# A change to a kernel

A Trainium2 kernel in raw Bass. Each change is traced through the code before it is run; then its result is given, and at the end why.

## The inputs

From the reference program:

~~~python
kernel_name = 'mk_gnn_resnorm_d2_gnn_r32_673f43'
_drawn_inputs = setup_inputs
def setup_inputs(seed: int=0):
    np.random.seed(seed)
    _w = jnp.asarray
    def _rec_inputs():
        import jax
        import jax.numpy as jnp
        _gk = jax.random.key(seed)
        x = 0.5001 + 0.2887 * jax.random.normal(jax.random.fold_in(_gk, 1), (3125, 128), jnp.float32)
        _s = jax.random.randint(jax.random.fold_in(_gk, 2), (50000,), 0, 3125, jnp.int32)
        _d = jax.random.randint(jax.random.fold_in(_gk, 3), (50000,), 0, 3125, jnp.int32)
        _loop = jnp.arange(3125, dtype=jnp.int32)
        src = jnp.concatenate([_s, _d, _loop])
        dst = jnp.concatenate([_d, _s, _loop])
        _o = jnp.argsort(dst, stable=True)
        src = src[_o]
        dst = dst[_o]
        edge_type_9 = jax.random.randint(jax.random.fold_in(_gk, 12), (103125,), 0, 9, jnp.int32)
        return (x, src, dst, edge_type_9)
    x, src, dst, edge_type_9 = _rec_inputs()
    def _L0_gnn_setup():
        import jax, jax.numpy as jnp
        import numpy as np
        N_NODES = 50000
        HIDDEN = 128
        N_REL = 9
        N_LAYERS = 3
        N_EDGES = 18750
        key = jax.random.key(seed)
        k1, k2, k3, k4, k5 = jax.random.split(key, 5)
        edge_index = jax.random.randint(k1, (2, N_EDGES), 0, N_NODES, dtype=jnp.int64 if jax.config.jax_enable_x64 else jnp.int32)
        edge_type = jax.random.randint(k2, (N_EDGES,), 0, N_REL, dtype=edge_index.dtype)
        embeddings = jax.random.uniform(k3, (N_NODES, HIDDEN), dtype=jnp.float32)
        weights = jax.random.uniform(k4, (N_LAYERS, N_REL, HIDDEN, HIDDEN), dtype=jnp.float32)
        biases = jax.random.uniform(k5, (N_LAYERS, N_REL, HIDDEN), dtype=jnp.float32)
        return {'edge_index': edge_index, 'edge_type': edge_type, 'embeddings': embeddings, 'weights': weights, 'biases': biases}
    _L0_gnn_all = _L0_gnn_setup()
    _L0_gnn_in = {k: v for k, v in _L0_gnn_all.items() if k in ('weights', 'biases')}
    del _L0_gnn_all
    def _L1_gnn_setup():
        import jax, jax.numpy as jnp
        import numpy as np
        N_NODES = 1250
        N_EDGES = 20000
        D_FEAT = 128
        key = jax.random.key(seed)
        k1, k2, k3, k4 = jax.random.split(key, 4)
        x = jax.random.normal(k1, (N_NODES, D_FEAT), dtype=jnp.float32)
        beta = jax.random.uniform(k2, (1,), dtype=jnp.float32)
        row = jax.random.randint(k3, (N_EDGES,), 0, N_NODES)
        col = (row + 1 + jax.random.randint(k4, (N_EDGES,), 0, N_NODES - 1)) % N_NODES
        edge_index = jnp.stack([row, col]).astype(jnp.int64)
        return {'x': x, 'beta': beta, 'edge_index': edge_index}
    _L1_gnn_all = _L1_gnn_setup()
    _L1_gnn_in = {k: v for k, v in _L1_gnn_all.items() if k in ('beta',)}
    del _L1_gnn_all
    return {'x': x, 'src': src, 'dst': dst, 'edge_type_9': edge_type_9, 'L0_gnn_weights': _L0_gnn_in['weights'], 'L0_gnn_biases': _L0_gnn_in['biases'], 'L1_gnn_beta': _L1_gnn_in['beta']}
def setup_inputs(seed=0):
    import zlib
    import numpy as np
    out = dict(_drawn_inputs(seed))
    spreads = {}
    factors = {}
    for name, (base, spread) in spreads.items():
        noise = np.random.default_rng([zlib.crc32(name.encode()), seed]).standard_normal(out[name].shape)
        drawn = base * np.exp(spread * noise) if base else spread * noise
        out[name] = jnp.asarray(drawn.astype(out[name].dtype))
    for name, factor in factors.items():
        out[name] = (out[name] * factor).astype(out[name].dtype)
    return out
~~~

## The kernel

This version passes the check below. Parts that the changes do not touch are left out, as marked.

~~~python
from contextlib import ExitStack
import concourse.bass as bass
from concourse import mybir
F32 = mybir.dt.float32
BF16 = mybir.dt.bfloat16
F16 = mybir.dt.float16
I32 = mybir.dt.int32
I16 = mybir.dt.int16
ALU = mybir.AluOpType
ACT = mybir.ActivationFunctionType
AX = mybir.AxisListType
P = 128
U = 8
HALF = 4
RB = 102
GR = 62
BODY = 24
PAIRS = 8
SLOTS = 4
BIG = 1.0e30
EPS = 1e-05
X0 = 6
KR = 28
KS = 14
ROW_BIT = 15
DIGIT = 11
ROW = 12
WHOLE = 1023
def gnn_program(nc, x, src, dst, edge_type, weights, biases, beta, out):
    N, D = x.shape
    E = src.shape[0]
    L, R = weights.shape[0], weights.shape[1]
    NB = -(-N // P)
    NP = NB * P
    LAST = N - (NB - 1) * P
    RF = R * D
    ET = -(-E // (P * U)) * U
    FULL = E // ET
    REST = E - FULL * ET
    assert D == P and FULL == P - 1
    MB = -(-N // RB)
    NK = MB + 1
    PAD_ROW = MB * RB
    NT = -(-((E + MB * (P - 1)) // P) // BODY) * BODY
    TURNS = NT // BODY
    KW = NT + BODY
    GT = -(-E // P)
    LAP = MB - 1
    ROUNDS = GT // GR
    assert GT + LAP <= NT and ROUNDS * GR == GT and GR >= LAP + BODY and NT % PAIRS == 0 and PAIRS % SLOTS == 0
    SLOT_SHIFT = 16
    SLOT_MUL = -(-(1 << SLOT_SHIFT) // GR)
    assert GT * SLOT_MUL < 1 << 24 and all(t * SLOT_MUL >> SLOT_SHIFT == t // GR for t in range(GT))
    HN = -(-MB // SLOTS)
    TC = -(-NT // P)
    PW = P + 32
    SLO = [max(0, P * c - 32) for c in range(TC)]
    SHI = [min(GT, P * c + P) for c in range(TC)]
    assert LAP <= 32
    CP = 332
    CA = 64
    WARM = 24
    FIRST_X = 8
    EP = ET - CP
    HW = NT // 2
    ROW_SHIFT = 19
    ROW_MUL = -(-(1 << ROW_SHIFT) // RB)
    BLOCK_SHIFT = 10
    NINTH_SHIFT = 13
    NINTH_MUL = -(-(1 << NINTH_SHIFT) // R)
    JB = 5
    JOINT_MUL = -(-(1 << BLOCK_SHIFT) // JB)
# ... lines 73 to 78 left out
    G3 = 3 * D
    XC = RF // G3
    XU = 5
    XB = 3
    XQ = NB * XC
    assert NB % XU == 0 and RF % G3 == 0
    XN = NB // XU
    BANKS = -(-NP // 512)
    assert BANKS == 7
    WIDTH = [min(512, NP - 512 * c) for c in range(BANKS)]
    EARLY = NB // XU - 1
    BLOCKS = [range(XU * k, XU * k + XU) for k in range(EARLY)]
    LATE_BLOCKS = range(XU * EARLY, NB)
    REACH = [P * XU * (k + 1) // RB + 1 if P * XU * (k + 1) % RB else P * XU * (k + 1) // RB for k in range(EARLY)]
    GROUPS = [range(REACH[k - 1] if k else 0, REACH[k]) for k in range(EARLY)]
    CUT = P * XU * EARLY // RB
    LATE_GROUPS, AGAIN_GROUPS = range(CUT, MB), range(0, CUT)
    AGAIN_BLOCKS = range(0, XU * EARLY)
    AT_TURN = [-(-(REACH[k] * NT // MB + BODY) // BODY) for k in range(EARLY)]
    PIECES = [1] * (NB - 1) + [XC]
    PAIR_BANKS, ALL_BANKS = (6, 7), (5, 6, 7)
    EARLY_STORES = [EARLY + PIECES[b] for b in LATE_BLOCKS]
    ALL_STORES = [EARLY + n for n in EARLY_STORES]
    assert AT_TURN[-1] < TURNS and all(a < b for a, b in zip(AT_TURN, AT_TURN[1:]))
    STORE_AT = {}
# ... lines 104 to 107 left out
    CG = NB // JB
    CW = JB * RB
    assert CG <= 8 - XB and CW <= 512 and SLOTS * D <= 512
    CB = 10
    CR = 5
    CTURNS = -(-NT // CB)
    CQ = CTURNS * CB
    QUIET = {TURNS * l + i for l in range(L) for i in (0, TURNS - 1)} - {0}
    CELLS_IN = [n for n in range(L * TURNS) if n not in QUIET]
    assert CTURNS <= len(CELLS_IN) and CELLS_IN[CTURNS - 1] < L * TURNS - 8
    CELLS_IN = {n: k for k, n in enumerate(CELLS_IN[0:CTURNS])}
    LAST_USE = NT - SLOTS
    assert GT + LAP <= LAST_USE
    assert CB % CR == 0 and CQ + CR < KW
    PARTS = [[] for _ in range(BODY)]
    for n in range(CG * CB):
        PARTS[n * BODY // (CG * CB)].append((n // CG, n % CG))
    BL = 3
    SC = BL * P
    CHUNKS = -(-NB // BL)
    SB = [min(BL, NB - BL * c) for c in range(CHUNKS)]
    SR = [min(P, MB * RB - P * (BL * c + n - 1)) for c, n in enumerate(SB)]
    SW = [P * (n - 1) + w for n, w in zip(SB, SR)]
    SK = CHUNKS * NB
    JL = 5
    SLICES = SK // JL
    VW = D + 1
    assert NB % JL == 0 and SC <= 512 and BL * VW <= 512 and SR[-1] >= LAST
    assert all(w == P for w in SR[:-1]) and SB[-1] == 1
    TO_TURN, TO_TOP, TO_SHIFT, LEAD = 2, 3, 5, NB + 7
    TO_PV, TO_OUT = LEAD + 2, LEAD + 4
    RING = 38
    assert RING >= TO_PV + 2
    table = nc.dram_tensor("scattered_edges", (P * NT, 1), I32, kind="Internal").ap()
    xts = [nc.dram_tensor("x_of_type", (R * NP, D), F32, kind="Internal").ap()]
    xts += [nc.dram_tensor(f"x_of_type_in_layer{l}", (R * NP, D), F32, kind="Internal").ap() for l in range(1, L)]
    counts = nc.dram_tensor("edge_counts", (NB, P, NP), F32, kind="Internal").ap()
    bias_parts = nc.dram_tensor("first_bias_in_parts", (3, RF), BF16, kind="Internal").ap()
    absent = nc.dram_tensor("edge_absent", (NB, P, NP), BF16, kind="Internal").ap()
    with ExitStack() as ctx:
        def sb(name, shape, dt=F32):
            return ctx.enter_context(nc.sbuf_tensor(name, shape, dt))
        def sem(name):
            return ctx.enter_context(nc.semaphore(name))
        nodes = sb("nodes", [P, NB, D + 1])
        wsb = sb("wsb", [P, L * R, D])
        bias = sb("bias", [P, L * RF])
        hB = sb("hB", [P, NP])
        ident = sb("ident", [P, P])
        negi = sb("negi", [P, P], BF16)
        diag = sb("diag", [P, 3 * P], BF16)
        zerob = sb("zerob", [P, 512], BF16)
# ... lines 160 to 170 left out
        betab = sb("betab", [P, 1])
# ... lines 172 to 184 left out
        REGION = 26900
        region = sb("region", [P, REGION])
        used = [0]
        def part(words, dt=F32):
            a = region[:, used[0]:used[0] + words]
            used[0] += words
            assert used[0] <= REGION, used[0]
            return a if dt == F32 else a.bitcast(dt)
        HALF_ET = ET // 2
        RAISE = float(1 << 17)
        assert NK == 32 and NT * P < 1 << 17 and HALF_ET <= 512 and max(CP, EP) <= 512
        eq = part(NK * ET // 2, BF16).rearrange("p (b t) -> p b t", b=NK)
        counted, summed = part(ET), part(ET)
        base_i, digit_i = part(ET, I32), part(ET, I32)
        base_h = part(ET // 2, F16)
        choose = part(NK * P // 2, F16).rearrange("p (b m) -> p b m", b=NK)
        raised, ltri_up = part(P), part(P // 2, BF16)
        unit_cols = part(48, BF16)
        twice, chosen, tot_diag = part(NK), part(NK), part(NK)
        bias_s, bias_d = part(D), part(D)
        bias_x = [part(D // 2, BF16) for _ in range(3)]
        used[0] = MB * D
        cols = part(EP * 4)
        oh_q = part(KR * P, F16).rearrange("p (u d q) -> p u d q", u=KR, d=2)
# ... lines 209 to 212 left out
        HALF_TURNS = CTURNS // 2
# ... lines 214 to 221 left out
        pos, posi, word = key1[:, 0:ET], blkt[:, 0:ET], key2[:, 0:ET].bitcast(I32)
        most = max(CP, EP)
        best = (pos, rowf[:, 0:ET])
        bias_t, ones_3 = bias[0:3, 0:RF // 2].bitcast(BF16), bias[0:3, RF // 2:RF // 2 + P // 2].bitcast(BF16)
        tmps = (blk[:, 0:most], wide[:, 0:most], rowf[:, 0:most], tab[:, 0:most].bitcast(F32))
        srci, dsti, typei = key1[:, 0:ET].bitcast(I32), key2[:, 0:ET].bitcast(I32), b7[:, 0:ET]
        used[0] = 0
# ... lines 229 to 256 left out
        x0 = [x0st[:, q, :] for q in range(X0 - 2)] + [spare[:, 0:G3], spare[:, G3:2 * G3]]
        iota_r = iota_w[:, 0:RB]
        ps = ctx.enter_context(nc.psum_tensor("ps", [P, 8, 512], F32))
# ... lines 260 to 262 left out
        s_edges = sem("s_edges")
        s_const = sem("s_const")
        s_pool = sem("s_pool")
        s_bias = sem("s_bias")
        s_parts = sem("s_parts")
        s_later = sem("s_later")
        s_choose = sem("s_choose")
        s_eq = sem("s_eq")
        s_bk = sem("s_bk")
# ... lines 272 to 278 left out
        s_x0c = sem("s_x0c")
        s_x0m = sem("s_x0m")
        s_x0e = sem("s_x0e")
        s_x0d = [sem(f"s_x0d{u}") for u in range(X0)]
# ... lines 283 to 325 left out
        s_res = sem("s_res")
        s_out = sem("s_out")
        marks = {}
        UNITS, CONSTANTS, BIAS_PARTS = 16, 21, 26
        block = ctx.enter_context(nc.Block())
        def values_of(eng, a, k, most, n, least=0):
            return nc.values_load_multi_w_load_instructions(
                a[0:1, bass.ds(k * n, n)], engines=[eng.engine], min_val=least, max_val=most)[1]
        def sums_at(k):
            return nc.values_load_multi_w_load_instructions(
                blkt[0:1, bass.ds(k * SLOTS, SLOTS)], engines=[mybir.EngineType.DVE], min_val=0, max_val=(MB - 1) * D,
                skip_runtime_bounds_check_because="blkt holds D times a group from 0 to MB - 1, made in this program")[1]
        def steps_at(k):
            both = nc.values_load_multi_w_load_instructions(
                steps_of[0:1, k, 0:PAIRS + PAIRS // SLOTS], engines=[mybir.EngineType.PE], min_val=0, max_val=(GR - 1) * D,
                skip_runtime_bounds_check_because="steps_of holds D times a tile's number modulo GR, and tiles due from 1 "
                                                  "to GT, made in this program")[1]
            return both[0:PAIRS], both[PAIRS:]
        def banks_at(k):
            return nc.values_load_multi_w_load_instructions(
                banks_due[k // HALF_TURNS][0:1, k % HALF_TURNS, :], engines=[mybir.EngineType.PE], min_val=0, max_val=CG * MB,
                skip_runtime_bounds_check_because="banks_due holds CG times a group's number from 1 to MB, made in this "
                                                  "program")[1]
        def reg_wait(eng, s, value):
            eng.wait_ge(s, value)
            eng.nop(nofuse=True)
        @block.vector
        def _(dve):
            steps = [0]
            def step(ins, mark=None):
                steps[0] += 1
                ins.then_inc(s_d, 1)
                dve.wait_ge(s_d, steps[0])
                if mark:
                    marks[mark] = steps[0]
# ... lines 361 to 375 left out
            for b in range(NK):
                nc_.tensor_scalar(eq[:, b, :], keyb, float(b), None, ALU.is_equal).then_inc(s_eq, 1)
            step(nc_.tensor_scalar(posi, posi, float(MB - 1), -float(RB), ALU.min, ALU.mult))
            step(nc_.tensor_tensor(posi, srci, posi, ALU.add))
# ... lines 380 to 382 left out
                                          op0=ALU.mult, op1=ALU.add))
            step(nc_.tensor_scalar(word, word, 1.0, None, ALU.add))
            tot, til, te, ts, off = (sm[:, i, :] for i in range(4, 9))
            H = 2 * NK
            dve.wait_ge(s_pool, CONSTANTS)
            dve.wait_ge(s_t, 1)
            nc_.tensor_copy(counted[0:H, 0:HALF_ET], ps[0:H, 0, 0:HALF_ET])
# ... lines 390 to 408 left out
            step(nc_.tensor_tensor_reduce(out=sm[0:H, 9, :], in0=twice[0:H, :], in1=off[0:H, :], scale=1.0, scalar=0.0,
                                          op0=ALU.mult, op1=ALU.add, accum_out=basecol[0:H, 0:1]))
            step(nc_.tensor_scalar(base_i[0:H, :], counted[0:H, :], basecol[0:H, 0:1], None, ALU.add))
            nc_.tensor_scalar(digit_i[0:NK, :], base_i[0:NK, :], DIGIT, None, ALU.arith_shift_right)
            step(nc_.tensor_scalar(digit_i[NK:H, :], base_i[NK:H, :], (1 << DIGIT) - 1, None, ALU.bitwise_and))
            step(nc_.tensor_copy(base_h[0:H, :], digit_i[0:H, :]), "bases")
            def place(lo, n, first):
                for b in range(NK):
                    k = first + b
                    a, made = best[b % 2][:, lo:lo + n], ps[:, b % 2, 0:n]
                    dve.wait_ge(s_bk, k + 1)
                    if b < 2:
                        nc_.tensor_copy(a, made).then_inc(s_bm, 1)
                    else:
                        dve.wait_ge(s_bm, k - 1)
                        nc_.tensor_tensor(a, a, made, ALU.max).then_inc(s_bm, 1)
                dve.wait_ge(s_bm, first + NK)
                step(nc_.tensor_tensor(pos[:, lo:lo + n], pos[:, lo:lo + n], best[1][:, lo:lo + n], ALU.max))
                step(nc_.tensor_scalar(posi[:, lo:lo + n], pos[:, lo:lo + n], -RAISE, None, ALU.add))
            def cells(lo, hi, mark):
                ti, tj = (t.bitcast(I32)[:, lo:hi] for t in tmps[0:2])
                step(nc_.tensor_scalar(ti, posi[:, lo:hi], P - 1, None, ALU.bitwise_and))
                step(nc_.tensor_scalar(tj, posi[:, lo:hi], 7, None, ALU.arith_shift_right))
                nc_.tensor_copy(pay[:, lo:hi, 0], word[:, lo:hi])
                step(nc_.scalar_tensor_tensor(out=pay[:, lo:hi, 1], in0=ti, scalar=float(NT), in1=tj,
                                              op0=ALU.mult, op1=ALU.add), mark)
            place(0, CA, 0)
            cells(0, CA, "first_cells")
            place(CA, CP - CA, NK)
            cells(CA, CP, "cells")
            place(CP, EP, 2 * NK)
            late = sm[:, 10, :]
            step(nc_.tensor_tensor(late, ts, smi[:, 2, :], ALU.subtract))
            step(nc_.tensor_tensor(tot[:, 0:MB], late[:, 1:NK], late[:, 0:MB], ALU.subtract))
# ... lines 443 to 455 left out
            past_t = gix[:, 0:NT].bitcast(F32)
            step(nc_.tensor_scalar(past_t, iota_s, endcol[:, 0:1], None, ALU.is_ge), "past")
            dve.wait_ge(s_fill, 16)
            dve.wait_ge(s_later, 32)
            parts = [t.bitcast(I32)[:, 0:EP] for t in tmps]
            nc_.tensor_scalar(parts[0], posi[:, CP:ET], P - 1, None, ALU.bitwise_and)
            nc_.tensor_scalar(parts[1], posi[:, CP:ET], 7, None, ALU.arith_shift_right)
# ... lines 463 to 468 left out
            def halves(n):
                return slice(n * HW, (n + 1) * HW)
# ... lines 471 to 503 left out
                    w = min(P, NT - P * c)
                    nc_.tensor_scalar(pick[0:w, c, 0:SHI[c] - SLO[c]], iota_s[0:w, SLO[c]:SHI[c]], tilecol[0:w, c:c + 1],
                                      None, ALU.is_equal)
            MIDWAY = range(8, 8 + 2 * (13 + TC), 2)
            for t in range(EP):
                k = t % KR
                q, c = (cols[:, 4 * t + n:4 * t + n + 1] for n in range(2))
# ... lines 511 to 527 left out
            def load_lanes(l):
                dve.wait_ge(s_ln, 1 + l)
            def one_hot(t):
                ins = nc_.tensor_scalar(oh[:, t % U, 0:RB], iota_r, rowf[:, t % NT:t % NT + 1], None, ALU.is_equal)
                if t % SLOTS == SLOTS - 1:
                    ins.then_inc(s_oh, 1)
            def cell_hots(q):
                nc_.tensor_scalar(cl[:, q % CR, :], lane_h, key1[:, q:q + 1], None, ALU.is_equal)
                nc_.tensor_scalar(cr[:, q % CR, :], lane_h[:, 0:CW], key2[:, q:q + 1], None, ALU.is_equal).then_inc(s_co, 1)
# ... lines 537 to 595 left out
            def take_turned(groups, banks, relu=True):
                for j, g in enumerate(range(groups[0], groups[-1] + 1, SLOTS)):
                    lo, hi = g * RB, min(g + SLOTS, groups[-1] + 1) * RB
                    dve.wait_ge(s_tn, turned[0] + 1)
                    summed = ps[:, banks[j % len(banks)], 0:hi - lo]
                    if relu:
                        ins = nc_.tensor_scalar(hB[:, lo:hi], summed, 0.0, None, ALU.max)
                    else:
                        ins = nc_.tensor_copy(hB[:, lo:hi], summed)
                    ins.then_inc(s_feat, 1)
                    turned[0] += 1
# ... lines 607 to 638 left out
            def moments(z, b):
                return nc_.bn_stats(stats[:, b, :], z[:, b, 0:D])
            def gather_moments():
                for b in range(NB):
                    ins = nc_.bn_aggr(mv[:, b, :], stats[:, b, :])
                step(ins)
# ... lines 645 to 671 left out
            def keep_max(a):
                c, j = divmod(a, NB)
                w = SW[c]
                dve.wait_ge(s_ev, a + 1)
                best = run[:, c % 2, 0:w]
                if j == 0:
                    nc_.tensor_copy(best, ring[:, a % RING, 0:w]).then_inc(s_mx, 1)
                else:
                    dve.wait_ge(s_mx, a)
                    nc_.tensor_tensor(best, best, ring[:, a % RING, 0:w], ALU.max).then_inc(s_mx, 1)
            def find_top(c):
                n, w = SB[c], SR[c]
                wide_ = P if n > 1 else w
                dve.wait_ge(s_tr, c + 1)
                step(nc_.tensor_reduce(top[0:w, BL * c:BL * c + n],
                                       ps[0:w, 6, 0:n * P].rearrange("p (b m) -> p b m", b=n),
                                       AX.X, ALU.max, negate=True))
                nc_.tensor_tensor(spread[0:w, 0:n * wide_].rearrange("p (b m) -> p b m", b=n),
                                  ident[0:w, 0:wide_].unsqueeze(1).to_broadcast([w, n, wide_]),
                                  top[0:w, BL * c:BL * c + n].unsqueeze(2).to_broadcast([w, n, wide_]),
                                  ALU.mult).then_inc(s_dg, 1)
            def shifted(b):
                c, j = divmod(b, NB)
                if j == 0:
                    dve.wait_ge(s_sh, c + 1)
                s_ = ring[:, b % RING, 0:SW[c]]
                nc_.tensor_tensor(s_, s_, shift[:, c % 2, 0:SW[c]], ALU.add).then_inc(s_bs, 1)
            def weighted(b):
                c, j = divmod(b, NB)
                k = b // JL
                if b % JL == 0:
                    dve.wait_ge(s_cl[k % 3], 16 * (k // 3 + 1))
                dve.wait_ge(s_be, b + 1)
                e = ring[:, b % RING, 0:SW[c]]
                nc_.scalar_tensor_tensor(out=e, in0=e, scalar=1.0, in1=ct[:, k % 3, j % JL, 0:SW[c]],
                                         op0=ALU.min, op1=ALU.mult).then_inc(s_bw, 1)
            outs = [0]
            def sums_of(c):
                return ps[0:SR[c], 4 + c % 2, 0:SB[c] * VW].rearrange("p (t w) -> p t w", w=VW)
# ... lines 711 to 739 left out
            FULL_C = CHUNKS - 1
# ... lines 741 to 753 left out
            def normed(b, w=P):
                return nc_.tensor_scalar(fin[0:w, b, :], fin[0:w, b, :], mv[0:w, b, 0:1], mv[0:w, b, 1:2],
                                         ALU.subtract, ALU.mult)
            NF = BL * FULL_C
# ... lines 758 to 781 left out
        def _(sp):
            sp.wait_ge(s_d, marks["cleared"])
            for a, t in ((src, srci), (dst, dsti), (edge_type, typei)):
                for lo, hi in ((0, 112), (112, FULL)):
                    sp.dma_start(t[lo:hi, :], a[lo * ET:hi * ET].rearrange("(p t) -> p t", t=ET)).then_inc(s_edges, 16)
                sp.dma_start(t[FULL:P, 0:REST], a[FULL * ET:E].rearrange("(p t) -> p t", p=1)).then_inc(s_edges, 16)
            sp.dma_start(bias_s[0:R, :], biases[0]).then_inc(s_bias, 16)
            sp.dma_start(nodes[:, 0:NB - 1, 0:D],
                         x[0:(NB - 1) * P, :].rearrange("(b p) d -> p b d", p=P)).then_inc(s_const, 16)
            sp.dma_start(nodes[0:LAST, NB - 1, 0:D], x[(NB - 1) * P:N, :]).then_inc(s_const, 16)
            sp.dma_start(nodes[LAST:P, NB - 1, 0:D], x[0:P - LAST, :]).then_inc(s_const, 16)
            sp.dma_start(wsb[:, :, :], weights.rearrange("l r e f -> e (l r) f")).then_inc(s_const, 16)
            sp.wait_ge(s_pool, BIAS_PARTS)
            for n in range(3):
                sp.dma_start(bias_parts[n].rearrange("(r d) -> r d", r=R), bias_x[n][0:R, :]).then_inc(s_parts, 16)
            sp.wait_ge(s_parts, 48)
            sp.dma_start(bias_t, bias_parts).then_inc(s_parts, 16)
            sp.dma_start(bias[:, RF:L * RF],
                         biases[1:L].rearrange("l r f -> (l r f)").partition_broadcast(P)).then_inc(s_later, 16)
            sp.dma_start(betab[:, :], beta.partition_broadcast(P)).then_inc(s_later, 16)
            sp.wait_ge(s_d, marks["filler"])
            cells = table.rearrange("(p t) w -> p (t w)", p=P)
            sp.dma_start(cells, tab[:, 0:NT]).then_inc(s_fill, 16)
            xv = [a.rearrange("(n r) d -> n r d", r=R) for a in xts]
            for q in range(NB * XC):
                b, c = q // XC, q % XC
                sp.wait_ge(s_x0e, q + 1)
                sp.dma_start(xv[0][b * P:(b + 1) * P, 3 * c:3 * c + 3, :],
                             x0[q % X0].rearrange("p (r d) -> p r d", r=3)).then_inc(s_x0d[q % X0], 16)
            sp.wait_ge(s_d, marks["columns"])
            sp.wait_ge(s_scat, 16 * CP)
            sp.dma_start(tab[:, 0:NT], cells).then_inc(s_srt, 16)
            given = [0]
            def store(l, b, cond=None):
                types = R // PIECES[b]
                for lo in range(0, R, types):
                    given[0] += XC // PIECES[b]
                    sp.wait_ge(s_xe, given[0])
                    sp.dma_start(xv[l][b * P:(b + 1) * P, lo:lo + types, :],
                                 xst[:, b % XU, lo * D:(lo + types) * D].rearrange("p (r d) -> p r d", r=types),
                                 cond=cond).then_inc(s_xd[b % XU], 16)
            def pass_on(l):
                for t in range(GT):
                    sp.wait_ge(s_g[t % GR], 16 * (ROUNDS * l + t // GR + 1))
                    sp.sem_inc(s_seq, 1)
                    if l < L - 1 and t in STORE_AT:
                        store(l + 1, STORE_AT[t])
# ... lines 829 to 840 left out
            def load_absent(k):
                if k >= 3:
                    sp.wait_ge(s_pa, JL * (k - 2))
                c, n = divmod(k, NB // JL)
                sp.dma_start(mk[:, k % 3, :, 0:SW[c]],
                             absent[JL * n:JL * n + JL, :, SC * c:SC * c + SW[c]].rearrange("j p m -> p j m"),
                             ).then_inc(s_mk[k % 3], 16)
            def load_counts(k):
                if k >= 3:
                    sp.wait_ge(s_bw, JL * (k - 2))
                c, n = divmod(k, NB // JL)
                sp.dma_start(ct[:, k % 3, :, 0:SW[c]],
                             counts[JL * n:JL * n + JL, :, SC * c:SC * c + SW[c]].rearrange("j p m -> p j m"),
                             ).then_inc(s_cl[k % 3], 16)
# ... lines 855 to 873 left out
        def _(pool):
# ... lines 875 to 893 left out
            nc_.tensor_scalar(negi[:, :], ident[:, :], -1.0, None, ALU.mult).then_inc(s_pool, 1)
            nc_.tensor_copy(diag[:, P:2 * P], ident[:, :]).then_inc(s_pool, 1)
            pool.wait_ge(s_pool, 12)
            done = [12]
            def finished(ins):
                done[0] += 1
                ins.then_inc(s_pool, 1)
                pool.wait_ge(s_pool, done[0])
            finished(nc_.memset(unit_cols[:, :], 0.0))
            for n in (NK - 1, 2 * NK - 1):
                finished(nc_.memset(unit_cols[:, n:n + 1], 1.0))
            finished(nc_.memset(ones_3, 1.0))
            assert done[0] == UNITS
            finished(nc_.tensor_tensor(twice[0:2 * NK, :], ident[0:2 * NK, 0:NK], ident[0:2 * NK, NK:2 * NK], ALU.add))
            finished(nc_.tensor_scalar(chosen[0:NK, :], twice[0:NK, :], float(1 << DIGIT), None, ALU.mult))
            finished(nc_.tensor_copy(chosen[NK:2 * NK, :], twice[NK:2 * NK, :]))
            finished(nc_.tensor_scalar(raised[:, :], ident[:, :], RAISE, None, ALU.mult))
            finished(nc_.tensor_tensor(ltri_up[:, :], raised[:, :], ltri, ALU.add))
            assert done[0] == CONSTANTS
            pool.wait_ge(s_bias, 16)
            finished(nc_.tensor_copy(bias_x[0][0:R, :], bias_s[0:R, :]))
            finished(nc_.tensor_tensor(bias_d[0:R, :], bias_s[0:R, :], bias_x[0][0:R, :], ALU.subtract))
            finished(nc_.tensor_copy(bias_x[1][0:R, :], bias_d[0:R, :]))
            finished(nc_.tensor_tensor(bias_d[0:R, :], bias_d[0:R, :], bias_x[1][0:R, :], ALU.subtract))
            finished(nc_.tensor_copy(bias_x[2][0:R, :], bias_d[0:R, :]))
            assert done[0] == BIAS_PARTS
            pool.wait_ge(s_fill, 16)
            pool.wait_ge(s_d, marks["first_cells"])
            for t in range(CP):
                if t == CA:
                    pool.wait_ge(s_d, marks["cells"])
                pool.indirect_dma_start(
                    out=table, out_offset=bass.IndirectOffsetOnAxis(ap=pay[:, t, 1:2], axis=0),
# ... lines 927 to 932 left out
            for l in range(L):
# ... lines 934 to 936 left out
                for t in range(GT):
                    last = t + SLOTS - 1 - GR + LAP
                    if t % SLOTS == 0 and t + SLOTS - 1 >= GR:
                        pool.wait_ge(s_used, NT // SLOTS * l + last // SLOTS + 1)
                    pool.indirect_dma_start(
                        out=grow[:, t % GR * D:(t % GR + 1) * D], out_offset=None, in_=xts[l],
                        in_offset=bass.IndirectOffsetOnAxis(ap=gix[:, t:t + 1], axis=0),
                    ).then_inc(s_g[t % GR], 16)
        @block.tensor
        def _(pe):
            pe.wait_ge(s_d, marks["zeros"])
            for n in range(WARM):
                pe.matmul(ps[:, 7, :], zerob[:, 0:P], zerob[:, :], start=True, stop=True)
            pe.wait_ge(s_pool, UNITS)
            for b in range(NK):
                pe.wait_ge(s_eq, b + 1)
                for n in range(2):
                    mm = pe.matmul(ps[0:2 * NK, n, 0:HALF_ET], unit_cols[:, NK - 1 - b:3 * NK - 1 - b],
                                   eq[:, b, n * HALF_ET:(n + 1) * HALF_ET], start=b == 0, stop=b == NK - 1)
            mm.then_inc(s_t, 1)
            def bucket(lo, n, b, k):
                if k >= 2:
                    pe.wait_ge(s_bm, k - 1)
                pe.matmul(ps[:, b % 2, 0:n], ltri_up[:, :], eq[:, b, lo:lo + n], start=True, stop=False)
                pe.matmul(ps[:, b % 2, 0:n], choose[0:2 * NK, b, :], base_h[0:2 * NK, lo:lo + n],
                          start=False, stop=True).then_inc(s_bk, 1)
            def turn_nodes(c):
                if c >= 2:
                    pe.wait_ge(s_x0c, c - 1)
                for b in range(4 * c, min(4 * c + 4, NB)):
                    mm = pe.transpose(ps[:, 2 + c % 2, (b % 4) * P:(b % 4 + 1) * P], nodes[:, b, 0:D], ident[:, :])
                mm.then_inc(s_x0t, 1)
            def first_x(q):
                b, c = divmod(q, XC)
                if c == 0 and b % 4 == 0 and b // 4 + 1 < BANKS:
                    turn_nodes(b // 4 + 1)
                if c == 0:
                    pe.wait_ge(s_x0c, b // 4 + 1)
                if q >= 4:
                    pe.wait_ge(s_x0e, q - 3)
                pe.matmul(ps[:, 4 + q % 4, 0:G3], ones_3, bias_t[:, c * G3:(c + 1) * G3],
                          start=True, stop=False)
                pe.matmul(ps[:, 4 + q % 4, 0:G3], hB[:, b * P:(b + 1) * P],
                          wsb[:, 3 * c:3 * c + 3, :].rearrange("p r d -> p (r d)"),
                          start=False, stop=True).then_inc(s_x0m, 1)
            pe.wait_ge(s_const, 64)
            turn_nodes(0)
            pe.wait_ge(s_parts, 64)
            for q in range(2):
                first_x(q)
            pe.wait_ge(s_d, marks["counts"])
            pe.matmul(ps[:, 0, 0:NK], ones[0:NK, :], tot_diag[0:NK, :], start=True, stop=True).then_inc(s_t, 1)
            for q in range(2, FIRST_X):
                first_x(q)
            pe.wait_ge(s_d, marks["bases"])
            pe.wait_ge(s_pool, CONSTANTS)
            pe.wait_ge(s_choose, 1)
            for b in range(NK):
                bucket(0, CA, b, b)
            for b in range(NK):
                bucket(CA, CP - CA, b, NK + b)
                if b % 2:
                    first_x(FIRST_X + b // 2)
            for b in range(NK):
                bucket(CP, EP, b, 2 * NK + b)
                if b % 2:
                    first_x(FIRST_X + NK // 2 + b // 2)
            for q in range(FIRST_X + NK, NB * XC):
                first_x(q)
            pe.wait_ge(s_x0e, NB * XC)
            pe.wait_ge(s_d, marks["past"])
            past_t = gix[:, 0:NT].bitcast(F32)
# ... lines 1009 to 1019 left out
            def turn(source, ready=None):
                for b in range(NB):
                    if ready and b % 4 == 0:
                        ready(b // 4)
                    mm = pe.transpose(ps[:, b // 4, (b % 4) * P:(b % 4 + 1) * P], source(b), ident[:, :])
                    if b % 4 == 3 or b == NB - 1:
                        mm.then_inc(s_t, 1)
# ... lines 1027 to 1090 left out
            def turn_steps():
                for b in range(CG):
                    mm = pe.transpose(ps[:, 5, RB + b * P // 2:RB + (b + 1) * P // 2].bitcast(BF16),
                                      steps_down[:, b * P:(b + 1) * P].bitcast(BF16), diag[:, P:2 * P])
                mm.then_inc(s_ln, 1)
# ... lines 1096 to 1111 left out
            def make_x(l, blocks, banks):
                first = made[0]
                for j, (b, c) in enumerate((b, c) for b in blocks for c in range(XC)):
                    if j >= len(banks):
                        pe.wait_ge(s_xe, first + j - len(banks) + 1)
                    pe.matmul(ps[:, banks[j % len(banks)], 0:G3], hB[:, b * P:(b + 1) * P],
                              wsb[:, l * R + 3 * c:l * R + 3 * c + 3, :].rearrange("p r d -> p (r d)"),
                              start=True, stop=True).then_inc(s_xm, 1)
                    made[0] += 1
# ... lines 1121 to 1156 left out
            def turn_max(c):
                w = SR[c]
                pe.wait_ge(s_mx, NB * (c + 1))
                for t in range(SB[c]):
                    mm = pe.transpose(ps[0:w, 6, t * P:(t + 1) * P], run[:, c % 2, t * P:t * P + w], ident[:, :])
                mm.then_inc(s_tr, 1)
            def spread_max(c):
                pe.wait_ge(s_dg, c + 1)
                pe.matmul(ps[:, 7, 0:SW[c]], ones[0:SR[c], :], spread[0:SR[c], 0:SW[c]],
                          start=True, stop=True).then_inc(s_rp, 1)
# ... lines 1167 to 1190 left out
        def _(act):
            def copy_turned(c):
                act.wait_ge(s_x0t, c + 1)
                n = min(4, NB - 4 * c)
                act.copy(hB[:, 4 * c * P:(4 * c + n) * P], ps[:, 2 + c % 2, 0:n * P]).then_inc(s_x0c, 1)
            act.wait_ge(s_pool, CONSTANTS - 2)
            act.copy(choose[0:2 * NK, :, :],
                     chosen[0:2 * NK, :].unsqueeze(2).to_broadcast([2 * NK, NK, P])).then_inc(s_choose, 1)
            copy_turned(0)
            for q in range(NB * XC):
                if q % (4 * XC) == 0 and q // (4 * XC) + 1 < BANKS:
                    copy_turned(q // (4 * XC) + 1)
                act.wait_ge(s_x0m, q + 1)
                if q >= X0:
                    act.wait_ge(s_x0d[q % X0], 16 * (q // X0))
                act.copy(x0[q % X0], ps[:, 4 + q % 4, 0:G3]).then_inc(s_x0e, 1)
            for t in range(EP):
                k = t % KR
                act.wait_ge(s_hot, t + 1)
# ... lines 1210 to 1223 left out
            def refill(c, b):
                at = {b * RB // P: P + b * RB % P, b * RB // P + 1: b * RB % P}
                own = [j for j in range(c * JB, (c + 1) * JB) if j in at and (at[j] >= P or at[j] > P - RB)]
                runs = [(c * JB, (c + 1) * JB)]
                if own:
                    runs = [(lo, hi) for lo, hi in ((c * JB, own[0]), (own[-1] + 1, (c + 1) * JB)) if lo < hi]
                for lo, hi in runs:
                    ins = act.copy(ps[:, c, (lo - c * JB) * RB:(hi - c * JB) * RB], zerob[:, 0:(hi - lo) * RB])
                for j in own:
                    ins = act.copy(ps[:, c, (j - c * JB) * RB:(j - c * JB + 1) * RB], diag[:, at[j]:at[j] + RB])
                ins.then_inc(s_cz, 1)
# ... lines 1235 to 1282 left out
            NF = BL * (CHUNKS - 1)
# ... lines 1284 to 1287 left out
_INS = ['x', 'src', 'dst', 'edge_type_9', 'L0_gnn_weights', 'L0_gnn_biases', 'L1_gnn_beta']
def kernel(**inputs):
# ... lines 1290 to 1295 left out
    for name in _INS:
        a = _np.ascontiguousarray(inputs[name])
        arrays[f"in_{name}_dram"] = a
        args.append(nc.dram_tensor(f"in_{name}_dram", a.shape, _mybir.dt.from_np(a.dtype), kind="ExternalInput").ap())
    n, d = inputs['x'].shape
    args.append(nc.dram_tensor("out_0_dram", (n, d), _mybir.dt.float32, kind="ExternalOutput").ap())
# ... lines 1302 to 1305 left out
~~~

## The check

Each version is built for the chip and then run in the instruction-level simulator with its race detector on. The run must end, and the outputs must be finite and agree with the reference within bounds. A version can fail by a data race, a semaphore race, a deadlock, NaN or inf, wrong values, a read of memory that it has not written, or a refusal by the build. The simulator fills memory that was never written with NaN and refuses most reads of bytes that still belong to an earlier tile. The race detector takes semaphore waits and drains, with what follows from them, as order. Queue order serves between TensorE's matmuls and transposes, except in the row-tile case below; on another engine it does not order a compute instruction's write after an earlier compute instruction's read, whatever the distance. It also counts as data races, when nothing orders them, two engines on one PSUM bank and 32-partition quadrant, reads included; two matmuls from different row tiles of one tiling mode into one bank and quadrant; and two Pool instructions in which different Q7 cores both read or both write the same 16 partitions, the cores being counted from each operand's start partition. A wait on an engine's compute instruction covers its earlier compute instructions. Most reads of SBUF or PSUM bytes last written under another tensor's name are refused, padding included.

## Change 1, to the kernel above

~~~diff
--- before.py
+++ after.py
@@ -59,8 +59,9 @@
     assert LAP <= 32
     CP = 332
     CA = 64
-    WARM = 24
-    FIRST_X = 8
+    WARM, WARM_COUNTS, WARM_PLAN = 24, 10, 12
+    FIRST_X = 4
+    SIXTH = 6
     EP = ET - CP
     HW = NT // 2
     ROW_SHIFT = 19
@@ -142,7 +143,6 @@
     xts = [nc.dram_tensor("x_of_type", (R * NP, D), F32, kind="Internal").ap()]
     xts += [nc.dram_tensor(f"x_of_type_in_layer{l}", (R * NP, D), F32, kind="Internal").ap() for l in range(1, L)]
     counts = nc.dram_tensor("edge_counts", (NB, P, NP), F32, kind="Internal").ap()
-    bias_parts = nc.dram_tensor("first_bias_in_parts", (3, RF), BF16, kind="Internal").ap()
     absent = nc.dram_tensor("edge_absent", (NB, P, NP), BF16, kind="Internal").ap()
     with ExitStack() as ctx:
         def sb(name, shape, dt=F32):
@@ -196,13 +196,11 @@
         eq = part(NK * ET // 2, BF16).rearrange("p (b t) -> p b t", b=NK)
         counted, summed = part(ET), part(ET)
         base_i, digit_i = part(ET, I32), part(ET, I32)
-        base_h = part(ET // 2, F16)
-        choose = part(NK * P // 2, F16).rearrange("p (b m) -> p b m", b=NK)
+        base_h = part(ET // 2, BF16)
+        choose = part(NK * P // 2, BF16).rearrange("p (b m) -> p b m", b=NK)
         raised, ltri_up = part(P), part(P // 2, BF16)
-        unit_cols = part(48, BF16)
+        unit_cols = part(64, BF16)
         twice, chosen, tot_diag = part(NK), part(NK), part(NK)
-        bias_s, bias_d = part(D), part(D)
-        bias_x = [part(D // 2, BF16) for _ in range(3)]
         used[0] = MB * D
         cols = part(EP * 4)
         oh_q = part(KR * P, F16).rearrange("p (u d q) -> p u d q", u=KR, d=2)
@@ -222,7 +220,6 @@
         pos, posi, word = key1[:, 0:ET], blkt[:, 0:ET], key2[:, 0:ET].bitcast(I32)
         most = max(CP, EP)
         best = (pos, rowf[:, 0:ET])
-        bias_t, ones_3 = bias[0:3, 0:RF // 2].bitcast(BF16), bias[0:3, RF // 2:RF // 2 + P // 2].bitcast(BF16)
         tmps = (blk[:, 0:most], wide[:, 0:most], rowf[:, 0:most], tab[:, 0:most].bitcast(F32))
         srci, dsti, typei = key1[:, 0:ET].bitcast(I32), key2[:, 0:ET].bitcast(I32), b7[:, 0:ET]
         used[0] = 0
@@ -263,9 +260,6 @@
         s_edges = sem("s_edges")
         s_const = sem("s_const")
         s_pool = sem("s_pool")
-        s_bias = sem("s_bias")
-        s_parts = sem("s_parts")
-        s_later = sem("s_later")
         s_choose = sem("s_choose")
         s_eq = sem("s_eq")
         s_bk = sem("s_bk")
@@ -326,7 +320,7 @@
         s_res = sem("s_res")
         s_out = sem("s_out")
         marks = {}
-        UNITS, CONSTANTS, BIAS_PARTS = 16, 21, 26
+        UNITS, CONSTANTS = 16, 23
         block = ctx.enter_context(nc.Block())
         def values_of(eng, a, k, most, n, least=0):
             return nc.values_load_multi_w_load_instructions(
@@ -383,7 +377,7 @@
                                           op0=ALU.mult, op1=ALU.add))
             step(nc_.tensor_scalar(word, word, 1.0, None, ALU.add))
             tot, til, te, ts, off = (sm[:, i, :] for i in range(4, 9))
-            H = 2 * NK
+            H = 3 * NK
             dve.wait_ge(s_pool, CONSTANTS)
             dve.wait_ge(s_t, 1)
             nc_.tensor_copy(counted[0:H, 0:HALF_ET], ps[0:H, 0, 0:HALF_ET])
@@ -409,10 +403,21 @@
             step(nc_.tensor_tensor_reduce(out=sm[0:H, 9, :], in0=twice[0:H, :], in1=off[0:H, :], scale=1.0, scalar=0.0,
                                           op0=ALU.mult, op1=ALU.add, accum_out=basecol[0:H, 0:1]))
             step(nc_.tensor_scalar(base_i[0:H, :], counted[0:H, :], basecol[0:H, 0:1], None, ALU.add))
-            nc_.tensor_scalar(digit_i[0:NK, :], base_i[0:NK, :], DIGIT, None, ALU.arith_shift_right)
-            step(nc_.tensor_scalar(digit_i[NK:H, :], base_i[NK:H, :], (1 << DIGIT) - 1, None, ALU.bitwise_and))
+            nc_.tensor_scalar(digit_i[0:NK, :], base_i[0:NK, :], 2 * SIXTH, None, ALU.arith_shift_right)
+            nc_.tensor_scalar(digit_i[NK:2 * NK, :], base_i[NK:2 * NK, :], SIXTH, (1 << SIXTH) - 1,
+                              ALU.arith_shift_right, ALU.bitwise_and)
+            step(nc_.tensor_scalar(digit_i[2 * NK:H, :], base_i[2 * NK:H, :], (1 << SIXTH) - 1, None, ALU.bitwise_and))
             step(nc_.tensor_copy(base_h[0:H, :], digit_i[0:H, :]), "bases")
-            def place(lo, n, first):
+            def add_first(q):
+                c = q % XC
+                if q == 0:
+                    dve.wait_ge(s_const, 96)
+                dve.wait_ge(s_x0m, q + 1)
+                if q >= X0:
+                    dve.wait_ge(s_x0d[q % X0], 16 * (q // X0))
+                nc_.tensor_tensor(x0[q % X0], ps[:, 4 + q % 4, 0:G3], bias[:, c * G3:(c + 1) * G3],
+                                  ALU.add).then_inc(s_x0e, 1)
+            def place(lo, n, first, products=None):
                 for b in range(NK):
                     k = first + b
                     a, made = best[b % 2][:, lo:lo + n], ps[:, b % 2, 0:n]
@@ -422,6 +427,9 @@
                     else:
                         dve.wait_ge(s_bm, k - 1)
                         nc_.tensor_tensor(a, a, made, ALU.max).then_inc(s_bm, 1)
+                    if products is not None and b % 4 == 3:
+                        for q in range(2):
+                            add_first(products + b // 4 * 2 + q)
                 dve.wait_ge(s_bm, first + NK)
                 step(nc_.tensor_tensor(pos[:, lo:lo + n], pos[:, lo:lo + n], best[1][:, lo:lo + n], ALU.max))
                 step(nc_.tensor_scalar(posi[:, lo:lo + n], pos[:, lo:lo + n], -RAISE, None, ALU.add))
@@ -434,9 +442,11 @@
                                               op0=ALU.mult, op1=ALU.add), mark)
             place(0, CA, 0)
             cells(0, CA, "first_cells")
-            place(CA, CP - CA, NK)
+            for q in range(FIRST_X):
+                add_first(q)
+            place(CA, CP - CA, NK, FIRST_X)
             cells(CA, CP, "cells")
-            place(CP, EP, 2 * NK)
+            place(CP, EP, 2 * NK, FIRST_X + NK // 2)
             late = sm[:, 10, :]
             step(nc_.tensor_tensor(late, ts, smi[:, 2, :], ALU.subtract))
             step(nc_.tensor_tensor(tot[:, 0:MB], late[:, 1:NK], late[:, 0:MB], ALU.subtract))
@@ -456,7 +466,6 @@
             past_t = gix[:, 0:NT].bitcast(F32)
             step(nc_.tensor_scalar(past_t, iota_s, endcol[:, 0:1], None, ALU.is_ge), "past")
             dve.wait_ge(s_fill, 16)
-            dve.wait_ge(s_later, 32)
             parts = [t.bitcast(I32)[:, 0:EP] for t in tmps]
             nc_.tensor_scalar(parts[0], posi[:, CP:ET], P - 1, None, ALU.bitwise_and)
             nc_.tensor_scalar(parts[1], posi[:, CP:ET], 7, None, ALU.arith_shift_right)
@@ -504,6 +513,8 @@
                     w = min(P, NT - P * c)
                     nc_.tensor_scalar(pick[0:w, c, 0:SHI[c] - SLO[c]], iota_s[0:w, SLO[c]:SHI[c]], tilecol[0:w, c:c + 1],
                                       None, ALU.is_equal)
+            for q in range(FIRST_X + NK, NB * XC):
+                add_first(q)
             MIDWAY = range(8, 8 + 2 * (13 + TC), 2)
             for t in range(EP):
                 k = t % KR
@@ -785,20 +796,13 @@
                 for lo, hi in ((0, 112), (112, FULL)):
                     sp.dma_start(t[lo:hi, :], a[lo * ET:hi * ET].rearrange("(p t) -> p t", t=ET)).then_inc(s_edges, 16)
                 sp.dma_start(t[FULL:P, 0:REST], a[FULL * ET:E].rearrange("(p t) -> p t", p=1)).then_inc(s_edges, 16)
-            sp.dma_start(bias_s[0:R, :], biases[0]).then_inc(s_bias, 16)
             sp.dma_start(nodes[:, 0:NB - 1, 0:D],
                          x[0:(NB - 1) * P, :].rearrange("(b p) d -> p b d", p=P)).then_inc(s_const, 16)
             sp.dma_start(nodes[0:LAST, NB - 1, 0:D], x[(NB - 1) * P:N, :]).then_inc(s_const, 16)
             sp.dma_start(nodes[LAST:P, NB - 1, 0:D], x[0:P - LAST, :]).then_inc(s_const, 16)
             sp.dma_start(wsb[:, :, :], weights.rearrange("l r e f -> e (l r) f")).then_inc(s_const, 16)
-            sp.wait_ge(s_pool, BIAS_PARTS)
-            for n in range(3):
-                sp.dma_start(bias_parts[n].rearrange("(r d) -> r d", r=R), bias_x[n][0:R, :]).then_inc(s_parts, 16)
-            sp.wait_ge(s_parts, 48)
-            sp.dma_start(bias_t, bias_parts).then_inc(s_parts, 16)
-            sp.dma_start(bias[:, RF:L * RF],
-                         biases[1:L].rearrange("l r f -> (l r f)").partition_broadcast(P)).then_inc(s_later, 16)
-            sp.dma_start(betab[:, :], beta.partition_broadcast(P)).then_inc(s_later, 16)
+            sp.dma_start(bias[:, :], biases.rearrange("l r f -> (l r f)").partition_broadcast(P)).then_inc(s_const, 16)
+            sp.dma_start(betab[:, :], beta.partition_broadcast(P)).then_inc(s_const, 16)
             sp.wait_ge(s_d, marks["filler"])
             cells = table.rearrange("(p t) w -> p (t w)", p=P)
             sp.dma_start(cells, tab[:, 0:NT]).then_inc(s_fill, 16)
@@ -900,23 +904,18 @@
                 ins.then_inc(s_pool, 1)
                 pool.wait_ge(s_pool, done[0])
             finished(nc_.memset(unit_cols[:, :], 0.0))
-            for n in (NK - 1, 2 * NK - 1):
+            for n in (NK - 1, 2 * NK - 1, 3 * NK - 1):
                 finished(nc_.memset(unit_cols[:, n:n + 1], 1.0))
-            finished(nc_.memset(ones_3, 1.0))
             assert done[0] == UNITS
-            finished(nc_.tensor_tensor(twice[0:2 * NK, :], ident[0:2 * NK, 0:NK], ident[0:2 * NK, NK:2 * NK], ALU.add))
-            finished(nc_.tensor_scalar(chosen[0:NK, :], twice[0:NK, :], float(1 << DIGIT), None, ALU.mult))
-            finished(nc_.tensor_copy(chosen[NK:2 * NK, :], twice[NK:2 * NK, :]))
+            H = 3 * NK
+            finished(nc_.tensor_tensor(twice[0:H, :], ident[0:H, 0:NK], ident[0:H, NK:2 * NK], ALU.add))
+            finished(nc_.tensor_tensor(twice[0:H, :], twice[0:H, :], ident[0:H, 2 * NK:H], ALU.add))
+            for n in range(3):
+                finished(nc_.tensor_scalar(chosen[n * NK:(n + 1) * NK, :], twice[n * NK:(n + 1) * NK, :],
+                                           float(1 << SIXTH * (2 - n)), None, ALU.mult))
             finished(nc_.tensor_scalar(raised[:, :], ident[:, :], RAISE, None, ALU.mult))
             finished(nc_.tensor_tensor(ltri_up[:, :], raised[:, :], ltri, ALU.add))
             assert done[0] == CONSTANTS
-            pool.wait_ge(s_bias, 16)
-            finished(nc_.tensor_copy(bias_x[0][0:R, :], bias_s[0:R, :]))
-            finished(nc_.tensor_tensor(bias_d[0:R, :], bias_s[0:R, :], bias_x[0][0:R, :], ALU.subtract))
-            finished(nc_.tensor_copy(bias_x[1][0:R, :], bias_d[0:R, :]))
-            finished(nc_.tensor_tensor(bias_d[0:R, :], bias_d[0:R, :], bias_x[1][0:R, :], ALU.subtract))
-            finished(nc_.tensor_copy(bias_x[2][0:R, :], bias_d[0:R, :]))
-            assert done[0] == BIAS_PARTS
             pool.wait_ge(s_fill, 16)
             pool.wait_ge(s_d, marks["first_cells"])
             for t in range(CP):
@@ -944,21 +943,23 @@
                     ).then_inc(s_g[t % GR], 16)
         @block.tensor
         def _(pe):
+            def keep_warm(n):
+                for _ in range(n):
+                    pe.matmul(ps[:, 3, :], zerob[:, 0:P], zerob[:, :], start=True, stop=True)
             pe.wait_ge(s_d, marks["zeros"])
-            for n in range(WARM):
-                pe.matmul(ps[:, 7, :], zerob[:, 0:P], zerob[:, :], start=True, stop=True)
+            keep_warm(WARM)
             pe.wait_ge(s_pool, UNITS)
             for b in range(NK):
                 pe.wait_ge(s_eq, b + 1)
                 for n in range(2):
-                    mm = pe.matmul(ps[0:2 * NK, n, 0:HALF_ET], unit_cols[:, NK - 1 - b:3 * NK - 1 - b],
+                    mm = pe.matmul(ps[0:3 * NK, n, 0:HALF_ET], unit_cols[:, NK - 1 - b:4 * NK - 1 - b],
                                    eq[:, b, n * HALF_ET:(n + 1) * HALF_ET], start=b == 0, stop=b == NK - 1)
             mm.then_inc(s_t, 1)
             def bucket(lo, n, b, k):
                 if k >= 2:
                     pe.wait_ge(s_bm, k - 1)
                 pe.matmul(ps[:, b % 2, 0:n], ltri_up[:, :], eq[:, b, lo:lo + n], start=True, stop=False)
-                pe.matmul(ps[:, b % 2, 0:n], choose[0:2 * NK, b, :], base_h[0:2 * NK, lo:lo + n],
+                pe.matmul(ps[:, b % 2, 0:n], choose[0:3 * NK, b, :], base_h[0:3 * NK, lo:lo + n],
                           start=False, stop=True).then_inc(s_bk, 1)
             def turn_nodes(c):
                 if c >= 2:
@@ -974,33 +975,29 @@
                     pe.wait_ge(s_x0c, b // 4 + 1)
                 if q >= 4:
                     pe.wait_ge(s_x0e, q - 3)
-                pe.matmul(ps[:, 4 + q % 4, 0:G3], ones_3, bias_t[:, c * G3:(c + 1) * G3],
-                          start=True, stop=False)
                 pe.matmul(ps[:, 4 + q % 4, 0:G3], hB[:, b * P:(b + 1) * P],
                           wsb[:, 3 * c:3 * c + 3, :].rearrange("p r d -> p (r d)"),
-                          start=False, stop=True).then_inc(s_x0m, 1)
+                          start=True, stop=True).then_inc(s_x0m, 1)
+            keep_warm(WARM_COUNTS)
             pe.wait_ge(s_const, 64)
             turn_nodes(0)
-            pe.wait_ge(s_parts, 64)
-            for q in range(2):
-                first_x(q)
             pe.wait_ge(s_d, marks["counts"])
             pe.matmul(ps[:, 0, 0:NK], ones[0:NK, :], tot_diag[0:NK, :], start=True, stop=True).then_inc(s_t, 1)
-            for q in range(2, FIRST_X):
+            for q in range(FIRST_X):
                 first_x(q)
+            pe.wait_ge(s_x0c, 2)
+            keep_warm(WARM_PLAN)
             pe.wait_ge(s_d, marks["bases"])
             pe.wait_ge(s_pool, CONSTANTS)
             pe.wait_ge(s_choose, 1)
             for b in range(NK):
                 bucket(0, CA, b, b)
-            for b in range(NK):
-                bucket(CA, CP - CA, b, NK + b)
-                if b % 2:
-                    first_x(FIRST_X + b // 2)
-            for b in range(NK):
-                bucket(CP, EP, b, 2 * NK + b)
-                if b % 2:
-                    first_x(FIRST_X + NK // 2 + b // 2)
+            for first, lo, n in ((NK, CA, CP - CA), (2 * NK, CP, EP)):
+                for b in range(NK):
+                    bucket(lo, n, b, first + b)
+                    if b % 4 == 3:
+                        for q in range(2):
+                            first_x(FIRST_X + (first - NK) // 2 + b // 4 * 2 + q)
             for q in range(FIRST_X + NK, NB * XC):
                 first_x(q)
             pe.wait_ge(s_x0e, NB * XC)
@@ -1194,16 +1191,10 @@
                 n = min(4, NB - 4 * c)
                 act.copy(hB[:, 4 * c * P:(4 * c + n) * P], ps[:, 2 + c % 2, 0:n * P]).then_inc(s_x0c, 1)
             act.wait_ge(s_pool, CONSTANTS - 2)
-            act.copy(choose[0:2 * NK, :, :],
-                     chosen[0:2 * NK, :].unsqueeze(2).to_broadcast([2 * NK, NK, P])).then_inc(s_choose, 1)
-            copy_turned(0)
-            for q in range(NB * XC):
-                if q % (4 * XC) == 0 and q // (4 * XC) + 1 < BANKS:
-                    copy_turned(q // (4 * XC) + 1)
-                act.wait_ge(s_x0m, q + 1)
-                if q >= X0:
-                    act.wait_ge(s_x0d[q % X0], 16 * (q // X0))
-                act.copy(x0[q % X0], ps[:, 4 + q % 4, 0:G3]).then_inc(s_x0e, 1)
+            act.copy(choose[0:3 * NK, :, :],
+                     chosen[0:3 * NK, :].unsqueeze(2).to_broadcast([3 * NK, NK, P])).then_inc(s_choose, 1)
+            for c in range(BANKS):
+                copy_turned(c)
             for t in range(EP):
                 k = t % KR
                 act.wait_ge(s_hot, t + 1)
~~~

### Trace

1. The diff, hunk by hunk.
   - Constants: three warm counts, `FIRST_X` 8 to 4, new `SIXTH = 6`.
   - DRAM tensor `bias_parts` goes.
   - `base_h` and `choose` become BF16, `unit_cols` grows to 64 words, and `bias_s`, `bias_d`, `bias_x` go.
   - `bias_t` and `ones_3` go; so do `s_bias`, `s_parts`, `s_later`. `CONSTANTS` becomes 23.
   - DVE: `H` is 96, three digits replace two, and `add_first` moves PSUM banks 4 to 7 plus `bias` into `x0`. A loop over `FIRST_X` adds the first four products, `place` calls it for more, and a tail loop adds the rest. The wait on `s_later` goes.
   - SP: the bias chain goes. Bias for all layers and beta now load on `s_const`.
   - Pool: three unit columns, three `chosen` bands, bias splitting removed.
   - PE: `keep_warm` writes bank 3, count matmuls have 96 output rows, `first_x` is one matmul, and the product schedule changes.
   - ACT: copies 96 rows of `choose`, does only `copy_turned`, no longer drains products.

2. Sizes. N = 3125, so NB = 25, NP = 3200 and BANKS = 7. E = 103125 gives ET = 808, HALF_ET = 404 and EP = 476. RF = 1152, G3 = 384, XC = 3, and 75 products. NK = 32 and NT = 840.

3. Do the new Pool counts meet their asserts? Twelve, plus one memset, plus three columns is 16 = `UNITS`. Two `twice` adds, three `chosen` bands, `raised` and `ltri_up` make 23 = `CONSTANTS`. ACT's `CONSTANTS - 2` is 21, reached when the third `chosen` band is complete. `twice` is updated in place only after `pool.wait_ge(s_pool, done[0])`. This closes.

4. Does the unit-column slice stay in range and choose the right rows? The tile has 128 BF16 columns. For b = 0 the slice is 31:127, with ones at local 0, 32 and 64. For b = 15 it is 16:112, with ones at 15, 47 and 79. For b = 31 it is 0:96, with ones at 31, 63 and 95. Counts land in rows b, b+32 and b+64. The 404 FP32 output columns fit one 2 KiB bank.

5. Are the BF16 digits exact? Positions are below 840*128 = 107520. The top digit is position >> 12, at most 26; the others are at most 63. Multipliers are 4096, 64 and 1. All are exact in BF16, and the products accumulate in FP32 in PSUM. The bands start at partitions 0, 32 and 64. The lines computing `off` are partly left out, so its third band cannot be read here.

6. Can `keep_warm` overwrite a bank still being read? `WARM` and `WARM_COUNTS` precede `turn_nodes(0)`, which writes bank 2. `first_x(0)` calls `turn_nodes(1)`, which writes bank 3. Before `keep_warm(WARM_PLAN)` stands `pe.wait_ge(s_x0c, 2)`, so ACT's copy of bank 3 is complete. `turn_nodes(3)` reuses bank 3 later on the same TensorE queue. Closed.

7. Do PE and DVE number products alike? First 0 to 3 on both. In the second placement, b = 3 gives 4 and 5, b = 15 gives 10 and 11, b = 31 gives 18 and 19. The third gives 20 to 35, and the tails give 36 to 74. `first_x(4)` needs `s_x0e >= 1`, met by DVE's four earlier adds. PE's b = 4 bucket has k = 36 and needs `s_bm >= 35`, signalled by DVE's b = 2, ahead of that b = 3 add pair. No cycle there.

8. Could SP's ring hold DVE up? `add_first(6)` waits for `s_x0d[0] >= 16`, and SP gets there after `marks["filler"]`. In the passing version PE's `first_x(10)`, inside the second placement, needed `s_x0e >= 7`, and ACT's seventh copy needed the same store. So that mark had to come without finishing the second placement. Closed by this dependence.

9. Could the tail of `add_first` be behind a DVE wait on PE work that itself follows `pe.wait_ge(s_x0e, NB * XC)`? Lines between `halves` and `MIDWAY` are left out. The printed `pick` lines are indented deeper than the DVE body's top level, which is compatible with a routine consumed midway, but the printed lines do not settle it. No finding rests on this.

10. Are bias bytes and beta ready? DVE's first `add_first` has `dve.wait_ge(s_const, 96)`. Six DMAs of 16 give exactly 96, so this wait means all landed, covering the removed `s_later` wait, which came later on DVE.

11. Does PE's wait still mean what it meant? SP issues, with no wait between:
   - `nodes[:, 0:NB - 1, 0:D]`, +16
   - `nodes[0:LAST, ...]`, +16
   - `nodes[LAST:P, ...]`, +16
   - `wsb[:, :, :]`, +16
   - `bias[:, :]`, +16
   - `betab[:, :]`, +16

   All six go to `s_const`. PE's line is unchanged: `pe.wait_ge(s_const, 64)`, then `turn_nodes(0)` reading `nodes[:, 0..3, 0:D]`, and soon `first_x(0)` reading `wsb`. Before, four DMAs made 64 the total. Now 64 of 96 can come from other sets.

12. Does issue order on SP rescue it? The Trainium skill's DMA page says completion is not FIFO per issuing engine, and that two in-flight DMAs sharing a semaphore let a wait pass before the earlier one has landed, since the later one's engine increments fill the count. It also says HWDGE posts 16 - k at once. `nodes[0:53]` has 53 rows, a prime, so k = 1 on its outer dimension: 15 of its 16 can come before its data. `betab` has one word per partition, against 27 × 128 words per partition for `wsb`. Beta, bias and three of the first four can meet 64 with `wsb` or a `nodes` load incomplete.

13. Is any other wait holding PE? `marks["zeros"]`, `UNITS`, `s_eq` and `marks["counts"]` follow edge loads, memsets and DVE counting; no printed one waits for the `nodes` and `wsb` loads. DVE's wait for 96 sits in `add_first(0)`, after the first placement, while PE's first transposes and first four products come earlier. It cannot order them. SP itself waits only at `marks["filler"]`, after all six are issued. The suspicion holds.

14. Weighing. The digit split, warm matmuls and product interleave close on their printed lines. Step 9 stays open only through left-out lines. The certain fault is the wait for 64 that increments from six unordered DMAs can meet: a semaphore race present on every schedule. Unlanded `nodes` or `wsb` bytes would be its data side, but the ambiguous wait is the root and is expected to be reported. The forecast is a semaphore race at PE's `s_const` wait.

Verdict before the run: it fails with a semaphore race (chance of passing: 7 in 100).

### Result

The version failed with a semaphore race.

~~~text
SemaphoreRace: PE (I-45158) waits for semaphore $101 s_const >= 64, which can be met by SP (I-30653) (incremented it to 16), SP (I-30654) (incremented it to 32), SP (I-30655) (incremented it to 48), SP (I-30656) (incremented it to 64) and also by SP (I-30655) (incremented it to 48), SP (I-30656) (incremented it to 64), SP (I-30657) (incremented it to 80), SP (I-30658) (incremented it to 96): on hardware the wait may pass after either.
~~~

## Trying a fix

Steps 11 to 13 found it: PE I-45158 is `pe.wait_ge(s_const, 64)`. SP's I-30653 to I-30656 match the four node and weight loads; I-30657 and I-30658 match bias and beta, which need their own semaphore so that 64 is again a full total.

~~~diff
--- before.py
+++ after.py
@@ -261,4 +261,5 @@
         s_const = sem("s_const")
         s_pool = sem("s_pool")
+        s_later = sem("s_later")
         s_choose = sem("s_choose")
         s_eq = sem("s_eq")
@@ -412,5 +413,5 @@
                 c = q % XC
                 if q == 0:
-                    dve.wait_ge(s_const, 96)
+                    dve.wait_ge(s_later, 32)
                 dve.wait_ge(s_x0m, q + 1)
                 if q >= X0:
@@ -802,6 +803,6 @@
             sp.dma_start(nodes[LAST:P, NB - 1, 0:D], x[0:P - LAST, :]).then_inc(s_const, 16)
             sp.dma_start(wsb[:, :, :], weights.rearrange("l r e f -> e (l r) f")).then_inc(s_const, 16)
-            sp.dma_start(bias[:, :], biases.rearrange("l r f -> (l r f)").partition_broadcast(P)).then_inc(s_const, 16)
-            sp.dma_start(betab[:, :], beta.partition_broadcast(P)).then_inc(s_const, 16)
+            sp.dma_start(bias[:, :], biases.rearrange("l r f -> (l r f)").partition_broadcast(P)).then_inc(s_later, 16)
+            sp.dma_start(betab[:, :], beta.partition_broadcast(P)).then_inc(s_later, 16)
             sp.wait_ge(s_d, marks["filler"])
             cells = table.rearrange("(p t) w -> p (t w)", p=P)
~~~

`s_const` totals 64 again and `s_later` totals 32, so each wait needs every load on its semaphore. DVE still gets node ordering through PE's wait and `s_x0m`. Unchanged left-out waits for 64 would also remain exact. One semaphore returns where three were removed. The remaining risk is a hidden second fault, chiefly DVE's tail of `add_first` behind left-out waits, or an alias of `x0`; both seem unlikely. Chance of passing: 84 in 100.

The patched version passed the check.

The run confirms that the semaphore race is gone and that no second fault shows in the simulator; the patched version was not run on a chip. The patch cures the fault by restoring a full total to each semaphore. It adds no wait, and PE's first transposes and first four products still need not wait for bias or beta; from `first_x(4)` on, PE waits on `s_x0e`, which follows DVE's wait for both. Raising PE's wait to 96 was another place to mend, untested, and would have made them wait.

## Why change 1 failed

The deciding rule is that an increment left out of a wait's count that can fill in for a counted one, as each +16 here can, is safe only when it is ordered after the wait or after the increments counted; `bias` and `betab` were ordered after neither. The Trainium skill's DMA page gives the cause on a chip: completion is not FIFO per issuing engine. Before the change `betab` and the later layers' bias counted on `s_later`.

On a chip. A chip could read stale bytes here: the skill page reports stale data read through such a shared semaphore; this kernel was not run on one.

The trace in hindsight. Steps 11 to 13 decided it. One step has a false phrase. Step 13 says "SP itself waits only at `marks["filler"]`"; SP also waits at `marks["cleared"]` before the edge loads and at later points. What holds is that no wait stands between the six loads. Recounted and right: 23 for `CONSTANTS`, 53 rows and k = 1 for the `0:LAST` load, products 4 to 35 in the placements and 36 to 74 after. Step 5 left `off` and step 9 left the tail of `add_first` open on left-out lines; the patched version passes with both unchanged, which settles them for the simulator.

To carry over. When a change adds DMAs to a semaphore that another engine already waits on, compare each existing wait's value with the new total: a wait below the total, where nothing holds the added DMAs back until it has passed or until the counted loads have landed, no longer names which loads have landed.
